# A change to a kernel

A Trainium2 kernel in Tile for eight cores. Each change is traced through the code before it is run; then its result is given, and at the end why.

## The inputs

From the reference program:

~~~python
kernel_name = 'mk_hybrid_d1_jaxref_r8_451470'
~~~

The reference program's inputs, by name, type and shape, before any split over the cores:

~~~text
L0_attn_a_X: bfloat16 [8, 256, 128]
L0_attn_a_Wq: bfloat16 [128, 256]
L0_attn_a_Wk: bfloat16 [128, 256]
L0_attn_a_Wv: bfloat16 [128, 256]
L0_attn_a_Wo: bfloat16 [256, 128]
L0_attn_a_lambda_q1: bfloat16 [16, 8]
L0_attn_a_lambda_k1: bfloat16 [16, 8]
L0_attn_a_lambda_q2: bfloat16 [16, 8]
L0_attn_a_lambda_k2: bfloat16 [16, 8]
L0_attn_a_rms_scale: bfloat16 [16]
L0_attn_b_Wq: bfloat16 [128, 128]
L0_attn_b_Wk: bfloat16 [128, 128]
L0_attn_b_Wv: bfloat16 [128, 128]
L0_attn_b_Wo: bfloat16 [128, 128]
L0_ffn_fc1_A: bfloat16 [32, 128, 64]
L0_ffn_fc1_B: bfloat16 [32, 64, 512]
L0_ffn_fc2_A: bfloat16 [32, 512, 64]
L0_ffn_fc2_B: bfloat16 [32, 64, 128]
L0_ffn_fc1_logits: bfloat16 [32]
L0_ffn_fc2_logits: bfloat16 [32]
~~~

## The kernel

This version passes the check below. Parts that the changes do not touch are left out, as marked.

~~~python
from contextlib import ExitStack
import numpy as np
from concourse import mybir, bass
F32 = mybir.dt.float32
BF = mybir.dt.bfloat16
ACT = mybir.ActivationFunctionType
ALU = mybir.AluOpType
AX = mybir.AxisListType
ET = mybir.EngineType
PSUM = bass.MemoryType.PSUM
CORES = ("core_a", "core_b", "hbm")
# ... lines 12 to 33 stand in the diff
        "L0_ffn_fc1_B": (None, None, CORES),
# ... lines 35 to 46 stand in the diff
        self.kind, self.shape, self.dt = kind, shape, dt
        self.ops = []
        self.slot = None
# ... lines 50 to 76 stand in the diff
                o.deps.append((buf.ops[0], 0.0))
            buf.ops.append(o)
# ... lines 79 to 84 stand in the diff
        while todo:
            o = todo.pop()
            yield o
            for d, _ in o.deps:
# ... lines 89 to 98 stand in the diff
        out = []
        for i in seq:
            o = self.ops[i]
            t = max([free.get(o.eng, 0.0)] + [d.end + l for d, l in o.deps])
            if o.buf is not None:
                t = max([t] + [e + self.LAT.get(g, 0.14) for g, e in o.buf.last.items() if g != o.eng])
                if o.alloc:
                    q = "e" if o.buf.slot == "r" else o.buf.slot
                    t = max(t, held.get(q, 0.0))
            o.start, o.end = t, t + (pe_time(t, o.dur) if o.eng == "PE" else o.dur)
            free[o.eng] = o.end
            if o.buf is not None:
                o.buf.last[o.eng] = o.end
                q = "e" if o.buf.slot == "r" else o.buf.slot
                held[q] = max(held.get(q, 0.0), o.end + 0.14)
            out.append(o)
        order = {o: i for i, o in enumerate(out)}
# ... lines 116 to 121 stand in the diff
            o.prio = o.dur + max([u.prio + l for u, l in o.users], default=0.0) + o.bonus
        left = {o: len(o.deps) for o in self.ops}
        ready = {o: 0.0 for o in self.ops}
        cand = [o for o in self.ops if not left[o]]
        free = {}
        held = {s: None for ss in slots.values() for s in ss}
        def slot_for(o):
            best = None
            for s in slots[o.buf.kind]:
                b = held["e" if s == "r" else s]
                if b is None:
                    t = 0.0
                elif b == "retired" or any(x.start is None for x in b.ops):
# ... lines 135 to 141 left out
        while cand:
# ... lines 143 to 155 left out
            t0, o0, _ = min(est, key=lambda e: (e[0], -e[1].prio))
# ... lines 157 to 180 left out
def fill_pe(plan, slots, emit):
# ... lines 182 to 208 left out
    fill = []
# ... lines 210 to 224 left out
def kernel(tc, ins, outs):
# ... lines 226 to 243 left out
    rlam, lgr, lgp, rrms = T([128, 4, 128], BF), T([128, 2, 32], BF), T([128, 2], BF), T([128, 1], BF)
    wo = T([128, 2, 128], BF)
# ... lines 246 to 252 left out
    with nc.allow_non_contiguous_dma(reason="small"):
        for i, n in enumerate(["L0_ffn_fc1_logits", "L0_ffn_fc2_logits"]):
            nc.sync.dma_start(out=lgr[:, i, :], in_=ins[n][:].partition_broadcast(128))
            nc.sync.dma_start(out=lgp[:, i:i + 1],
                              in_=ins[n][:].rearrange("(k o) -> k o", o=1).unsqueeze(1).to_broadcast([32, 4, 1]))
    nc.sync.dma_start(out=A1[:], in_=ins["L0_ffn_fc1_A"].rearrange("k i r -> i k r"))
    nc.sync.dma_start(out=B1[:], in_=ins["L0_ffn_fc1_B"].rearrange("k (a j) f -> (k a) j f", j=16))
    nc.sync.dma_start(out=wo[:], in_=ins["L0_attn_a_Wo"].rearrange("(m p) d -> p m d", p=128))
    for i, n in enumerate(["Wq", "Wk", "Wv", "Wo"]):
        nc.sync.dma_start(out=bw[i][:], in_=ins["L0_attn_b_" + n][:, :])
    nc.sync.dma_start(out=A2[:], in_=ins["L0_ffn_fc2_A"].rearrange("k i r -> i k r"))
    nc.sync.dma_start(out=B2[:], in_=ins["L0_ffn_fc2_B"].rearrange("k (a j) f -> (k a) j f", j=16))
    wz = T([128, 128], BF)
# ... lines 266 to 272 stand in the diff
    def psum_width(n):
        return 0.065 + 1.04e-3 * n
    def dve(dur, fn, deps=(), buf=None, bonus=0.0):
        return S.op("DVE", dur, fn, deps, buf, bonus)
    def pe(dur, fn, deps=(), buf=None, bonus=0.0, cols=None):
        o = S.op("PE", dur, fn, deps, buf, bonus)
        o.cols = cols
        return o
    acts = {}
    def act(key, dur, fn, deps=(), buf=None):
# ... lines 283 to 288 stand in the diff
        return S.op("D" + name, t, None)
    D = {n: arrive(n, t) for n, t in dict(x0=2.25, wq=2.8, wk=3.0, x1=3.4, wv=3.75, A1=8.3, B1=9.1, lg=5.5, wo=9.4,
                                          bw=10.2, lam=5.8, A2=11.6, B2=13.2).items()}
# ... lines 292 to 294 left out
    ident, tri, bd, sel = T([128, 128], BF), T([128, 128], BF), T([128, 16], BF), T([128, 4], F32)
    tri64, bdm = T([128, 64], BF), T([128, 16, 9], BF)
    selB, ntri = T([128, 4, 128], BF), T([128, 128], F32)
    Va = [T([128, 16, 17], BF) for t in range(2)]
    V2 = [T([128, 8, 17], BF) for t in range(2)]
    vb = [T([128, 16, 9], BF) for t in range(2)]
    gp = nc.gpsimd
    gp.memset(ident[:], 0.0)
    gp.affine_select(out=ident[:], in_=ident[:], compare_op=ALU.not_equal, fill=1.0, base=0,
                     pattern=[[-1, 128]], channel_multiplier=1)
# ... lines 305 to 308 left out
        gp.dma_start(out=rrms[:], in_=ins["L0_attn_a_rms_scale"][:].rearrange("(e o) -> e o", o=1)
                     .unsqueeze(0).to_broadcast([8, 16, 1]))
    gp.memset(bd[:], 1.0)
    gp.affine_select(out=bd[:], in_=bd[:], compare_op=ALU.is_ge, fill=0.0, base=0,
                     pattern=[[-8, 16]], channel_multiplier=1)
    gp.affine_select(out=bd[:], in_=bd[:], compare_op=ALU.is_ge, fill=0.0, base=7,
                     pattern=[[8, 16]], channel_multiplier=-1)
# ... lines 316 to 320 left out
    def k_tri():
        gp.memset(tri[:], 1.0)
        gp.affine_select(out=tri[:], in_=tri[:], compare_op=ALU.is_ge, fill=0.0, base=0,
                         pattern=[[1, 128]], channel_multiplier=-1)
# ... lines 325 to 328 left out
    c_tri = pool(0.75, k_tri, [(pool_t0, 0)], bonus=100)
    big = T([128, 4, 128], BF)
    def k_big():
        gp.memset(big[:], 0.0)
        gp.affine_select(out=big[:], in_=big[:], compare_op=ALU.is_ge, fill=-30000.0, base=0,
                         pattern=[[0, 4], [1, 128]], channel_multiplier=-1)
    c_big = pool(0.75, k_big, [c_tri], bonus=90)
    def k_late():
        gp.tensor_copy(tri64[0:64, :], tri[0:64, 0:64])
        gp.tensor_copy(tri64[64:128, :], tri[64:128, 64:128])
        gp.tensor_copy(bdm[:], bd[:].unsqueeze(2).to_broadcast([128, 16, 9]))
    c_late = pool(0.62, k_late, [c_tri])
    c_sel = dve(0.085, lambda: nc.vector.tensor_reduce(out=sel[:], in_=bd[:].rearrange("p (g j) -> p j g", j=4),
                                                       axis=AX.X, op=ALU.max), [c_bd], bonus=50)
    c_selB = pool(0.55, lambda: gp.tensor_copy(selB[:], sel[:].unsqueeze(2).to_broadcast([128, 4, 128])), [c_sel, c_tri])
    def k_ntri():
        gp.memset(ntri[:], 0.0)
        gp.affine_select(out=ntri[:], in_=ntri[:], compare_op=ALU.is_ge, fill=-1e30, base=0,
                         pattern=[[-1, 128]], channel_multiplier=1)
    pool(0.4, k_ntri, [c_tri])
    def layernorm_T(key, src, dst, dep, pooled=False, bonus=0.0, buf=None):
        st, mv, rs, xn = T([128, 6], F32), T([128, 2], F32), T([128, 1], F32), T([128, 128], BF)
# ... lines 351 to 357 stand in the diff
            a = act(key + "e", 0.1, lambda: nc.scalar.activation(out=rs[:], in_=rs[:], func=ACT.Exp, scale=-0.5), [a])
        a = dve(0.3, lambda: nc.vector.tensor_scalar(out=xn[:], in0=src(), scalar1=mv[:, 0:1], scalar2=rs[:],
# ... lines 360 to 366 stand in the diff
    def project(t, m, dep, on_act=False):
        ms_ = slice(m * 128, (m + 1) * 128)
        kb, qb = Buf("pj", [128, 128], F32), Buf("pj", [128, 128], F32)
        a = pe(0.06, lambda: nc.tensor.matmul(qb.t[:], lhsT=wq[:, ms_], rhs=xnT[:, t, :], start=True, stop=True),
# ... lines 371 to 389 stand in the diff
        mx, ld, lsm = T([128, 2], F32), T([128, 2, 33], F32), T([128, 2], F32)
        V = nc.vector
        m = dve(0.135, lambda: V.tensor_reduce(out=mx[:], in_=lgr[:], axis=AX.X, op=ALU.max), [D["lg"]])
        a = dve(0.135, lambda: V.tensor_sub(ld[:, :, 0:32], lgr[:], mx[:].unsqueeze(2).to_broadcast([128, 2, 32])), [m])
        b = dve(0.07, lambda: V.tensor_sub(ld[:, :, 32], lgp[:], mx[:]), [m])
        e = act("softmax", 0.15, lambda: nc.scalar.activation(out=ld[:], in_=ld[:], func=ACT.Exp), [a, b])
        a = dve(0.135, lambda: V.tensor_reduce(out=lsm[:], in_=ld[:, :, 0:32], axis=AX.X, op=ALU.add), [e])
        a = dve(0.08, lambda: V.reciprocal(lsm[:], lsm[:]), [a])
        return dve(0.07, lambda: V.tensor_mul(ew[:], ld[:, :, 32], lsm[:]), [a, e])
# ... lines 399 to 411 stand in the diff
    def pv(o, Ps, t, m, gh, ss):
        for i in range(2):
            for j in range(4):
                u = (gh * 2 + i) * 4 + j
                h, br = u // 2, u % 2
                for n, s in enumerate(ss):
                    v = V2[s][:, h, :] if (t == 1 and m == 1 and br == 1) else Va[s][:, m * 8 + h, :]
# ... lines 419 to 422 left out
    ndiag = [0]
    def attn_half(t, m, kq, vdeps):
        ob = Buf("o", [128, 512], F32)
        ob.spare = lambda t: t[:, 384:512]
        ss = list(range(t, -1, -1))
        last = None
        for gh in range(2):
            Ps, Pd = {}, []
            for s in ss:
                b = Buf("s", [128, 2, 512], F32)
                P = T([128, 2, 4, 128], BF, "P")
                if s == t:
                    ndiag[0] += 1
                on_pe = s == t and ndiag[0] in PE_MASKS
                def mm(b=b, s=s, gh=gh, on_pe=on_pe):
                    if on_pe:
                        for i in range(2):
                            nc.tensor.matmul(b.t[:, i, :], lhsT=ident[:], rhs=big[:], start=True, stop=False,
                                             skip_group_check=True)
                    for i in range(2):
                        g = gh * 2 + i
                        r = slice(32 * g, 32 * g + 32)
                        nc.tensor.matmul(b.t[:, i, :], lhsT=KT[m][s][r, :], rhs=QM[m][t][r, :, :],
                                         start=not on_pe, stop=True, tile_position=(32 * g, 0), skip_group_check=on_pe)
                a = pe(0.225 + (0.43 if on_pe else 0), mm, [kq[m, s][0], kq[m, t][1]] + ([c_big] if on_pe else []), b,
                       cols=256 + 1024 * on_pe)
                a = act(f"E{t}{m}{gh}{s}", 0.904, lambda b=b, P=P: nc.scalar.activation(
# ... lines 450 to 469 stand in the diff
        sq, on = T([128, 8, 16], F32), T([128, 128], BF)
        ms = ms0[:, m, :] if t == 0 else T([128, 8], F32)[:]
        a = dve(0.165, lambda: nc.vector.reciprocal(rec[:], oview(ob)[:, :, :, 16]), dep, ob)
        if not (t == 1 and m == 1):
# ... lines 474 to 485 stand in the diff
            return lambda r: attn_post2(r, c, t, m, oT, oc, ms, on)
        else:
            a = act(f"RMS{t}{m}l", 0.193, lambda: nc.scalar.activation(out=ms, in_=ms, func=ACT.Ln, bias=eps16[:]), [a])
            a = act(f"RMS{t}{m}e", 0.1, lambda: nc.scalar.activation(out=ms, in_=ms, func=ACT.Exp, scale=-0.5), [a])
        return attn_post2(a, c, t, m, oT, oc, ms, on)
    def rms_both(deps):
        a = act("RMS0l", 0.193, lambda: nc.scalar.activation(out=ms0[:], in_=ms0[:], func=ACT.Ln, bias=eps16[:]), deps)
        return act("RMS0e", 0.1, lambda: nc.scalar.activation(out=ms0[:], in_=ms0[:], func=ACT.Exp, scale=-0.5), [a])
# ... lines 494 to 504 stand in the diff
        V = nc.vector
        sm, pn, mxs, PT = safe_tiles
        for gh in range(2):
            for i in range(2):
                g = gh * 2 + i
                r = slice(32 * g, 32 * g + 32)
                b = Buf("s", [128, 2, 512], F32)
                scv = lambda b=b: b.t[:].rearrange("p a c -> p (a c)").rearrange("p (j w) -> p j w", j=4)
                def mm(scv=scv, r=r, g=g):
                    for j in range(4):
                        for s in range(t + 1):
                            nc.tensor.matmul(scv()[:, j, s * 128:(s + 1) * 128], lhsT=QM[m][t][r, j, :],
                                             rhs=KT[m][s][r, :], start=True, stop=True, tile_position=(32 * g, 0))
# ... lines 518 to 520 left out
                a = dve(0.6, lambda scv=scv: V.tensor_add(sm[:, :, t * 128:w], scv()[:, :, t * 128:w],
                                                          ntri[:].unsqueeze(1).to_broadcast([128, 4, 128])), [a], b)
                a = dve(1.1, lambda: V.tensor_reduce(out=mxs[:], in_=sm[:, :, 0:w], axis=AX.X, op=ALU.max), [a])
                a = dve(1.1, lambda: V.tensor_sub(sm[:, :, 0:w], sm[:, :, 0:w],
                                                  mxs[:].unsqueeze(2).to_broadcast([128, 4, w])), [a])
                a = act(f"X{t}{m}{gh}{i}", 0.9, lambda: nc.scalar.activation(
                    out=pn[:, :, 0:w], in_=sm[:, :, 0:w], func=ACT.Exp, scale=SC), [a])
                for s in range(t + 1):
                    bt = Buf("ps", [128, 4, 128], BF)
# ... lines 530 to 532 left out
                    a = pe(0.25, tr, [a], bt)
                    a = dve(0.6, lambda bt=bt, s=s, i=i: V.tensor_copy(PT[s][:, i], bt.t[:]), [a], bt)
                prev = a
# ... lines 536 to 542 stand in the diff
    def acc(t, lhsT, rhs, last=False):
        nc.tensor.matmul(res.t[:, t, :], lhsT=lhsT, rhs=rhs, start=False, stop=last, skip_group_check=True)
    def attn_out(t, oT, dep):
        def mm():
            for m in range(2):
                acc(t, oT[:, m, :], wos[:, m, :])
        return pe(0.115, mm, dep, res)
    W1, W2 = T([128, 8, 64], BF), T([128, 4, 128], BF)
    w1m = T([128, 64], BF)
    ccs = {}
    def compose(c_ew):
        A1T, A2T, w2f = T([128, 16, 128], BF), T([128, 16, 64], BF), T([64, 128], BF)
        A1v = A1[:].rearrange("i k r -> i (k r)").rearrange("i (p j) -> i j p", j=16)
        A2v = A2[:].rearrange("i k r -> i (k r)").rearrange("i (p j) -> i j p", j=16)
        ev = []
        for hf in range(2):
            b = Buf("ps", [128, 8, 128], BF)
            def tr(b=b, hf=hf):
# ... lines 561 to 586 stand in the diff
                tc.collective(replica_groups=[list(range(8))], shared_outs=[W1[:], W2[:]], sems=2))
            cc.remote_dma_broadcast_einops(W1[:], w1m[:], remote_sem=cc.sems[0], repeat="R p f -> S p R f")
        def send2():
            cc = ccs["cc"]
            for t in range(4):
                cc.remote_dma_broadcast_einops(W2[:, t, :], w2f[t:64:4, :], remote_sem=cc.sems[1],
                                               repeat="R q o -> S (R q) o")
# ... lines 594 to 598 left out
        s1 = pool(0.1, send1, [a1], bonus=20)
        s2 = pool(0.3, send2, [a2, s1], bonus=20)
        g1 = pool(0.05, wait1, [(s1, 1.7), s2])
        return g1, pool(0.05, wait2, [(s2, 1.7), g1])
    bT = T([128, 4, 128], BF)
    def prep_b():
        b = Buf("ps", [128, 4, 128], BF)
        def tr():
# ... lines 607 to 613 stand in the diff
        hb = Buf("o", [128, 512], F32)
        g = T([128, 4, 128], BF)
        hv = lambda: hb.t[:].rearrange("p (f k) -> p f k", f=4)
# ... lines 617 to 625 left out
        return pe(0.235, mm2, [a, dep2], res)
    kn = [T([128, 128], BF) for t in range(2)]
    def attn_b_qkv(t, xT3, dep, c_bT):
        pb = Buf("o", [128, 512], F32)
        pq = lambda: pb.t[:].rearrange("p (f k) -> p f k", f=4)
        def mm():
            for i in range(2):
                nc.tensor.matmul(pq()[:, i, :], lhsT=bT[:, i, :], rhs=xT3[:], start=True, stop=True)
            nc.tensor.matmul(pq()[:, 2, :], lhsT=xT3[:], rhs=bT[:, 1, :], start=True, stop=True)
            nc.tensor.matmul(pq()[:, 3, :], lhsT=xT3[:], rhs=bT[:, 2, :], start=True, stop=True)
        p = pe(0.225, mm, [dep, c_bT], pb)
        e, r, e2, r2 = T([128, 2, 128], F32), T([128, 2, 128], F32), T([128, 128], F32), T([128, 128], F32)
        qk, qm = T([128, 2, 128], BF), T([128, 4, 128], BF)
# ... lines 639 to 651 stand in the diff
        V = nc.vector
        St, Sd = {}, []
        for n in range(2):
            if t == 0 and n == 0:
                continue
            srcs = [(kn[0][:], vb[0][:])] if t == 1 else []
            dep = [prev["k"], prev["v"]] if t == 1 else []
            if n == 1:
                srcs.append((kn[t][0:64, :], vb[t][0:64]))
                dep += [c["k"], c["v"]]
            b = Buf("pl", [128, 144], F32)
# ... lines 663 to 665 left out
                                     start=(i == 0), stop=(i == len(srcs) - 1))
            a = pe(0.07 * len(srcs), mm, dep, b)
            St[n] = T([128, 144], BF)
# ... lines 669 to 675 stand in the diff
                    nc.tensor.matmul(ob.t[64 * n:64 * n + 64, 0:144], lhsT=qk[:, 0, 64 * n:64 * n + 64], rhs=St[n][:],
                                     start=True, stop=False, skip_group_check=True, tile_position=(0, 64 * n))
        od = [pe(0.07 * len(St), inter, Sd + [c["q"]], ob, cols=144 * len(St))]
        for gh in range(2):
            b = Buf("s", [128, 2, 512], F32)
            P = T([128, 2, 4, 64], BF)
            def mm(b=b, gh=gh):
                for i in range(2):
                    g = gh * 2 + i
                    rr = slice(32 * g, 32 * g + 32)
                    for n in range(2):
                        cs = slice(64 * n, 64 * n + 64)
                        nc.tensor.matmul(b.t[cs, i, 0:256], lhsT=qk[rr, 1, cs], rhs=qm[rr, :, cs], start=True, stop=True,
                                         tile_position=(32 * g, 64 * n))
            b.spare = lambda t: t[:, 1, 384:512]
            a = pe(0.225, mm, [c["q"], c["m"]], b, cols=256)
            sv = lambda b=b: b.t[:, :, 0:256].rearrange("p a (j q) -> p a j q", j=4)
            if gh == 0:
                a = dve(0.602, lambda P=P, sv=sv: V.tensor_mul(
                    P[:], sv(), tri64[:].unsqueeze(1).unsqueeze(1).to_broadcast([128, 2, 4, 64])), [a, c_late], b)
# ... lines 696 to 702 stand in the diff
                for i in range(2):
                    for j in range(4):
                        h = (gh * 2 + i) * 4 + j
                        for n in range(2):
                            cs = slice(64 * n, 64 * n + 64)
                            nc.tensor.matmul(ob.t[cs, h * 9:(h + 1) * 9], lhsT=P[cs, i, j, :], rhs=vb[t][cs, h, :],
                                             start=(n not in St), stop=True, skip_group_check=True,
                                             tile_position=(64 * n, 64 * n))
            od.append(pe(0.5, mm2, [a, c["v"], od[0]], ob, cols=72))
        obv = lambda: ob.t[:, 0:144].rearrange("p (h e) -> p h e", e=9)
        rec, on, oTb = T([128, 16], F32), T([128, 128], BF), T([128, 128], BF)
        a = dve(0.165, lambda: V.reciprocal(rec[:], obv()[:, :, 8]), od, ob)
        a = dve(0.202, lambda: V.tensor_mul(on[:].rearrange("p (h e) -> p h e", e=8), obv()[:, :, 0:8],
# ... lines 716 to 722 stand in the diff
        am, ab, bm = T([128, 2, 2], F32), T([128, 2], BF), T([1, 1], F32)
        ad = []
        for n, w in enumerate((wq, wkk)):
            b = Buf("pl", [128, 512], F32)
# ... lines 727 to 730 left out
            a = pe(0.225, mm, dep, b, bonus=-5)
            for m in range(2):
                ad.append(dve(0.33, lambda b=b, n=n, m=m: nc.vector.tensor_reduce(
                    out=am[:, n, m:m + 1], in_=b.t[:, m * 256:(m + 1) * 256], axis=AX.X,
                    op=ALU.max, apply_absolute_value=True), [a], b, bonus=-5))
        a = dve(0.07, lambda: nc.vector.tensor_mul(ab[:], am[:, 0, :], am[:, 1, :]), ad, bonus=-5)
# ... lines 737 to 744 left out
    oT = [T([128, 2, 128], BF) for t in range(2)]
    xT2, xT3, xT4 = ([T([128, 128], BF) for t in range(2)] for _ in range(3))
    yo = [T([128, 128], BF) for t in range(2)]
    yall = [T([128, 8, 128], BF) for t in range(2)]
    n0 = layernorm_T("A0", lambda: xbf[:, 0, :], xnT[:, 0, :], [D["x0"]], bonus=20)
    kq = {}
    kq[0, 0] = project(0, 0, n0, on_act=True)
    n1 = layernorm_T("A1", lambda: xbf[:, 1, :], xnT[:, 1, :], [D["x1"]], bonus=10)
    v0 = project_v(0, n0)
    kq[1, 0] = project(0, 1, n0)
    kq[0, 1] = project(1, 0, n1)
    v1 = project_v(1, n1)
    kq[1, 1] = project(1, 1, n1)
    ob00, d00 = attn_half(0, 0, kq, [v0])
# ... lines 759 to 768 stand in the diff
    got1, got2 = compose(c_ew)
    c_bT = prep_b()
    r0 = res_init([D["x0"], D["x1"], c_ident, rms0])
# ... lines 772 to 778 stand in the diff
    table("T1", GELU)
    f0 = ffn("G0", 0, xT2[0], [x2, got1], got2)
    f1 = ffn("G1", 1, xT2[1], [x21, got1], got2)
    table("T2", LNEXP)
    c3 = layernorm_T("C0", lambda: res.t[:, 0, :], xT3[0][:], [f0], buf=res)
    b0 = attn_b_qkv(0, xT3[0], c3, c_bT)
    c3 = layernorm_T("C1", lambda: res.t[:, 1, :], xT3[1][:], [f1], buf=res)
    b1 = attn_b_qkv(1, xT3[1], c3, c_bT)
    y0 = attn_b(0, b0, None)
    x40 = layernorm_T("D0", lambda: res.t[:, 0, :], xT4[0][:], [y0], pooled=True, buf=res)
    y1 = attn_b(1, b1, b0)
    x41 = layernorm_T("D1", lambda: res.t[:, 1, :], xT4[1][:], [y1], pooled=True, buf=res)
    table("T5", GELU)
# ... lines 792 to 798 stand in the diff
            for b in befores:
                acts[k].deps.append((acts[b], 0.0))
    TABLE1 = [k for k in acts if k[0] in "AE" or k in ("softmax", "lambda") or k[:3] == "RMS"]
# ... lines 802 to 805 left out
    after(TABLE3, "T2")
    after(["T5"], *TABLE3)
# ... lines 808 to 814 stand in the diff
            if o.alloc:
                b = o.buf
                if b.kind == "res":
                    psE.close()
# ... lines 819 to 825 stand in the diff
    sums.clear()
    res.ops, res.last = [], {}
# ... lines 828 to 831 left out
    for t in range(2):
        fin = []
        for m in range(2):
            ob, d = attn_half_safe(t, m, c)
            c = attn_post(ob, d, t, m, oT[t], None)
            if t == 0:
                fin.append(c)
# ... lines 839 to 849 left out
    for t in range(2):
# ... lines 851 to 854 left out
        c = layernorm_T(f"UD{t}", lambda t=t: res.t[:, t, :], xT4[t][:], [c], buf=res)
    table("U3", GELU)
    for t in range(2):
        c = ffn(f"UH{t}", t, xT4[t], [c], last=True)
        c = dve(0.198, lambda t=t: nc.vector.tensor_copy(yo[t][:], res.t[:, t, :]), [c], res)
    order = list(acts.values())
    for a, b in zip(order, order[1:]):
        b.deps.append((a, 0.0))
    again = S.run({"s": ["s0", "s1"], "o": ["o0", "o1"], "ps": ["m"], "pl": ["m"], "res": ["r"], "-": ["e"]})
    with tc.If(safe < 1, preferred_fallthrough_block=False):
        for o in again:
# ... lines 866 to 872 stand in the diff
        for t in range(2):
            cc.wait_inc(cc.sems[t], 16, acquire=[yall[t][:]])
            nc.sync.dma_start(out=out[:, t * 128:(t + 1) * 128, :].rearrange("b p d -> p b d"), in_=yall[t][:])
    es.close()
~~~

## The check

Each version is built for the chip and then run in the instruction-level simulator with its race detector on. The run must end, and the outputs must be finite and agree with the reference within bounds. A version can fail by a data race, a semaphore race, a deadlock, NaN or inf, wrong values, a read of memory that it has not written, or a refusal by the build. The simulator fills memory that was never written with NaN and refuses most reads of bytes that still belong to an earlier tile. Tile gives a tile its slot at its first write; tiles of one tag take their slots in the order in which the code first writes them, while other ready work may be reordered; a deadlock over slots is found when the kernel is built.

## Change 1, to the kernel above

~~~diff
--- before.py
+++ after.py
@@ -12,22 +12,23 @@
 LNEXP = "natural_log_exp_and_others"
 GELU = "gelu_apprx_tanh_and_others"
 SEQ = [
-    0, 1, 2, 3, 4, 5, 6, 7, 8, 9, 10, 11, 12, 13, 14, 15, 22, 19, 23, 24, 25, 26, 33, 27, 34, 28, 35, 29, 16, 40,
-    36, 32, 42, 30, 31, 37, 17, 60, 45, 38, 56, 61, 43, 71, 39, 44, 46, 41, 50, 47, 57, 20, 79, 48, 72, 21, 51,
-    278, 73, 53, 49, 80, 58, 76, 54, 106, 74, 279, 77, 82, 280, 129, 18, 64, 52, 59, 62, 130, 137, 83, 78, 66, 55,
-    75, 81, 138, 132, 65, 90, 131, 118, 91, 63, 92, 67, 135, 133, 119, 93, 84, 68, 275, 85, 94, 69, 136, 86, 148,
-    110, 276, 87, 95, 70, 149, 277, 88, 140, 107, 134, 141, 139, 89, 281, 111, 143, 96, 142, 146, 151, 144, 152,
-    153, 104, 154, 147, 155, 145, 105, 97, 150, 156, 101, 157, 98, 108, 162, 158, 163, 102, 99, 282, 109, 112, 164,
-    114, 283, 165, 284, 166, 100, 103, 167, 159, 120, 168, 113, 121, 180, 160, 169, 115, 161, 170, 122, 116, 171,
-    123, 172, 124, 125, 173, 174, 175, 126, 176, 127, 117, 128, 177, 181, 178, 182, 179, 184, 183, 185, 188, 187,
-    186, 189, 204, 205, 190, 206, 191, 207, 192, 208, 193, 194, 209, 195, 210, 211, 198, 217, 196, 214, 197, 201,
-    199, 203, 213, 202, 219, 200, 212, 242, 220, 266, 218, 223, 221, 226, 215, 244, 224, 222, 227, 216, 225, 243,
-    228, 247, 245, 250, 248, 246, 229, 251, 249, 252, 230, 253, 231, 232, 254, 233, 255, 234, 256, 235, 257, 236,
-    258, 237, 259, 238, 260, 261, 239, 262, 240, 241, 263, 267, 264, 268, 265, 270, 269, 271, 273, 272, 274,
+    0, 1, 2, 3, 4, 5, 6, 7, 8, 9, 10, 11, 12, 13, 14, 15, 22, 19, 23, 24, 25, 26, 33, 27, 34, 28, 35, 29, 16, 43,
+    36, 30, 32, 42, 44, 31, 45, 37, 21, 60, 64, 17, 38, 56, 61, 66, 39, 40, 65, 278, 41, 20, 46, 275, 280, 57, 47,
+    76, 62, 48, 279, 50, 49, 52, 77, 79, 58, 51, 104, 55, 80, 132, 71, 277, 59, 276, 133, 18, 129, 72, 63, 281, 53,
+    75, 78, 130, 54, 137, 84, 81, 118, 138, 90, 131, 135, 119, 67, 146, 73, 68, 136, 74, 69, 82, 91, 83, 70, 134,
+    85, 105, 147, 140, 86, 139, 141, 92, 87, 143, 151, 110, 93, 152, 144, 88, 153, 148, 142, 94, 106, 149, 89, 145,
+    154, 95, 111, 155, 150, 107, 156, 112, 162, 157, 163, 96, 158, 97, 164, 98, 108, 101, 165, 113, 166, 99, 102,
+    159, 120, 167, 100, 282, 103, 109, 160, 168, 180, 121, 169, 114, 161, 115, 122, 170, 171, 123, 283, 172, 284,
+    124, 173, 125, 174, 175, 116, 126, 176, 127, 117, 177, 128, 178, 181, 179, 184, 182, 185, 183, 187, 186, 188,
+    204, 189, 205, 190, 206, 191, 207, 192, 208, 193, 194, 209, 195, 210, 211, 198, 196, 214, 197, 199, 201, 219,
+    212, 202, 200, 217, 203, 215, 213, 220, 266, 223, 218, 216, 221, 242, 244, 224, 222, 226, 245, 227, 225, 243,
+    228, 247, 250, 248, 246, 229, 251, 249, 252, 230, 253, 231, 232, 254, 233, 255, 234, 235, 256, 257, 236, 237,
+    258, 238, 259, 260, 261, 239, 262, 240, 241, 263, 267, 264, 268, 265, 270, 269, 271, 273, 272, 274,
 ]
-SLOT = """m e o0 o0 o1 m e m e o0 e e s1 m s0 s1 o1 s0 m e o0 o0 o0 e o1 e r o1 s0 s0
-    m s1 s1 s1 s0 o1 s1 s0 o0 m s1 o0 m o0 m s0 o0 m o0 s1 s0 m m o1 m o1 s0 s1 o1 o0
-    m o1 o1 o1 s0""".split()
+SLOT = """m m e o1 m o0 o1 e m m o1 o1 s1 m s0 s0 o0 s1 o0 o1 e m m o0 e o1 r o0 s1 s0
+    o1 s1 s0 s1 s0 o1 s0 s1 o0 m s0 o1 m s1 o0 o1 m s0 m s1 s0 m s1 o1 o0 o0 s1 s0 o1 s0
+    m o1 o0 o1 s1""".split()
+ALT = "010001100000110001111110000100000110020002000001011001110100010001"
 def input_shard_spec():
     return {
         "L0_attn_a_X": (CORES, None, None),
@@ -35,12 +36,12 @@
         "L0_ffn_fc2_A": (None, CORES, None),
     }
 class Op:
-    __slots__ = ("eng", "dur", "fn", "deps", "buf", "bonus", "idx", "prio", "start", "end", "users", "alloc", "plan", "cols")
+    __slots__ = ("eng", "dur", "fn", "deps", "buf", "bonus", "idx", "prio", "start", "end", "users", "alloc", "plan", "cols", "alts")
     def __init__(self, eng, dur, fn, deps, buf, bonus):
         self.eng, self.dur, self.fn, self.deps, self.buf, self.bonus = eng, dur, fn, deps, buf, bonus
         self.start = None
         self.users = []
-        self.cols = None
+        self.cols = self.alts = None
         self.alloc = False
 class Buf:
     def __init__(self, kind, shape, dt):
@@ -50,27 +51,21 @@
         self.t = None
         self.last = {}
         self.spare = None
+        self.spare_adds = False
 class Plan:
     LAT = {"PE": 0.20}
     def __init__(self):
         self.ops = []
         self.seq = {}
-    def op(self, eng, dur, fn, deps=(), buf=None, bonus=0.0, ordered=False):
+    def op(self, eng, dur, fn, deps=(), buf=None, bonus=0.0):
         dl = []
         for d in deps:
             if d is None:
                 continue
             if (d[0] if isinstance(d, tuple) else d).plan is not self:
                 continue
-            if isinstance(d, tuple):
-                dl.append(d)
-            else:
-                dl.append((d, 0.02 if (d.eng == eng == "PE") else self.LAT.get(d.eng, 0.14)))
-        if ordered and eng in self.seq:
-            dl.append((self.seq[eng], 0.0))
+            dl.append(d if isinstance(d, tuple) else (d, None))
         o = Op(eng, dur, fn, dl, buf, bonus)
-        if ordered:
-            self.seq[eng] = o
         if buf is not None:
             o.alloc = not buf.ops
             if buf.ops:
@@ -79,6 +74,8 @@
         o.idx, o.plan = len(self.ops), self
         self.ops.append(o)
         return o
+    def lat(self, d, o):
+        return 0.02 if d.eng == o.eng == "PE" else self.LAT.get(d.eng, 0.14)
     def topo(self):
         n = {o: len(o.users) for o in self.ops}
         todo = [o for o in self.ops if not n[o]]
@@ -89,10 +86,15 @@
                 n[d] -= 1
                 if not n[d]:
                     todo.append(d)
-    def replay(self, seq, slot):
+    def replay(self, seq, slot, alt):
         bufs = {}
         free, held = {}, {}
+        alt = iter(alt)
         for o in self.ops:
+            if o.alts:
+                o.eng, o.dur = o.alts[int(next(alt))]
+        for o in self.ops:
+            o.deps = [(d, self.lat(d, o) if l is None else l) for d, l in o.deps]
             if o.buf is not None and o.alloc:
                 o.buf.slot = slot[len(bufs)]
                 bufs[o.buf] = True
@@ -116,6 +118,7 @@
         return sorted(out, key=lambda o: (o.start, order[o]))
     def run(self, slots):
         for o in self.ops:
+            o.deps = [(d, self.lat(d, o) if l is None else l) for d, l in o.deps]
             for d, l in o.deps:
                 d.users.append((o, l))
         for o in self.topo():
@@ -266,7 +269,7 @@
     nc.vector.memset(wz[:], 0.0)
     def warm(n, r):
         t = r.spare(r.t) if isinstance(r, Buf) else pools[r].tile([128, 128], F32, name="b_" + r)[:]
-        fresh = r is not res
+        fresh = not (isinstance(r, Buf) and r.spare_adds)
         for i in range(n):
             nc.tensor.matmul(t, lhsT=wz[:], rhs=wz[:], start=fresh, stop=fresh, skip_group_check=True)
     S = Plan()
@@ -283,6 +286,25 @@
         assert key not in acts, key
         acts[key] = S.op("ACT", dur, fn, deps, buf, 0.0)
         return acts[key]
+    def either(alts, fn, deps=(), buf=None, bonus=0.0):
+        o = S.op(alts[0][0], alts[0][1], fn, deps, buf, bonus)
+        o.alts = alts
+        return o
+    def copy_to(e, dst, src):
+        if e == "ACT":
+            nc.scalar.activation(out=dst, in_=src, func=ACT.Copy)
+        else:
+            (nc.vector if e == "DVE" else nc.gpsimd).tensor_copy(dst, src)
+    def scale_to(e, dst, src, sc):
+        if e == "ACT":
+            nc.scalar.activation(out=dst, in_=src, func=ACT.Copy, scale=sc)
+        else:
+            (nc.vector if e == "DVE" else nc.gpsimd).tensor_scalar_mul(dst, src, sc)
+    def vec(e):
+        return nc.vector if e == "DVE" else nc.gpsimd
+    C128 = [("DVE", 0.131), ("ACT", 0.158)]
+    C128F = [("DVE", 0.198), ("ACT", 0.158)]
+    TT128 = [("DVE", 0.202), ("POOL", 0.41)]
     def pool(dur, fn, deps=(), buf=None, bonus=0.0):
         return S.op("POOL", dur, fn, deps, buf, bonus)
     def arrive(name, t):
@@ -351,7 +373,7 @@
         a = dve(0.2, lambda: nc.vector.bn_stats(out=st[:], in_=src()), dep, buf, bonus)
         a = m = dve(0.075, lambda: nc.vector.bn_aggr(out=mv[:], in_=st[:]), [a], None, bonus)
         if pooled:
-            a = dve(0.07, lambda: nc.vector.tensor_scalar_add(rs[:], mv[:, 1:2], 1e-5), [a], None, bonus)
+            a = either([("DVE", 0.07), ("POOL", 0.19)], lambda e: vec(e).tensor_scalar_add(rs[:], mv[:, 1:2], 1e-5), [a], None, bonus)
             a = pool(0.51, lambda: gp.tensor_tensor(out=rs[:], in0=rs[:], in1=mhalf[:, 0:1], op=ALU.pow), [a], None, bonus)
         else:
             a = act(key + "l", 0.19, lambda: nc.scalar.activation(out=rs[:], in_=mv[:, 1:2], func=ACT.Ln, bias=eps5[:]), [a])
@@ -360,7 +382,7 @@
                                                      op0=ALU.subtract, op1=ALU.mult), [a, m], buf, bonus)
         b = Buf("pj" if key[0] == "A" else "ps" if key == "B0" else "pl", [128, 128], BF)
         a = pe(0.06, lambda: nc.tensor.transpose(out=b.t[:], in_=xn[:], identity=ident[:]), [a, c_ident], b, bonus)
-        return dve(0.131, lambda: nc.vector.tensor_copy(dst, b.t[:]), [a], b, bonus)
+        return either(C128, lambda e: copy_to(e, dst, b.t[:]), [a], b, bonus)
     xnT = T([128, 2, 128], BF)
     QM = [[T([128, 4, 128], BF) for t in range(2)] for m in range(2)]
     KT = [[T([128, 128], BF) for t in range(2)] for m in range(2)]
@@ -371,19 +393,22 @@
                [dep, D["wq"]], qb, bonus=BQ[t, m])
         c = pe(0.06, lambda: nc.tensor.matmul(kb.t[:], lhsT=wkk[:, ms_], rhs=xnT[:, t, :], start=True, stop=True),
                [dep, D["wk"]], kb, bonus=BQ[t, m])
-        if on_act:
-            k = act(f"KT{m}{t}", 0.16, lambda: nc.scalar.activation(out=KT[m][t][:], in_=kb.t[:], func=ACT.Copy), [c], kb)
-        else:
-            k = dve(0.198, lambda: nc.vector.tensor_copy(KT[m][t][:], kb.t[:]), [c], kb, bonus=BQ[t, m])
-        q = dve(0.602, lambda: nc.vector.tensor_mul(QM[m][t][:], qb.t[:].unsqueeze(1).to_broadcast([128, 4, 128]),
-                                                    sel[:].unsqueeze(2).to_broadcast([128, 4, 128])), [a, c_sel], qb, bonus=BQ[t, m])
+        k = either(C128F, lambda e: copy_to(e, KT[m][t][:], kb.t[:]), [c], kb, bonus=BQ[t, m])
+        def masked(e):
+            if e == "DVE":
+                nc.vector.tensor_mul(QM[m][t][:], qb.t[:].unsqueeze(1).to_broadcast([128, 4, 128]),
+                                     sel[:].unsqueeze(2).to_broadcast([128, 4, 128]))
+            else:
+                for j in range(4):
+                    scale_to(e, QM[m][t][:, j, :], qb.t[:], sel[:, j:j + 1])
+        q = either([("DVE", 0.602), ("ACT", 0.64)], masked, [a, c_sel], qb, bonus=BQ[t, m])
         return k, q
     BQ = {(0, 0): 60, (0, 1): 40, (1, 0): 10, (1, 1): 0}
     def project_v(t, dep):
         b = Buf("pj", [128, 256], F32)
         a = pe(0.115, lambda: nc.tensor.matmul(b.t[:], lhsT=xnT[:, t, :], rhs=wv[:], start=True, stop=True),
                [dep, D["wv"]], b, bonus=20)
-        return dve(0.331, lambda: nc.vector.tensor_copy(Va[t][:, :, 0:16], b.t[:].rearrange("p (h e) -> p h e", e=16)),
+        return either([("DVE", 0.331), ("ACT", 0.264)], lambda e: copy_to(e, Va[t][:, :, 0:16], b.t[:].rearrange("p (h e) -> p h e", e=16)),
                    [a, c_tri], b, bonus=20)
     nlam, wos, ew = T([128, 16], F32), T([128, 2, 128], BF), T([128, 2], F32)
     def softmax_params():
@@ -399,13 +424,13 @@
     def lambda_params():
         lp, pr, rs4 = T([128, 2, 128], F32), T([128, 32], F32), T([128, 1], F32)
         V = nc.vector
-        a = pool(0.75, lambda: gp.tensor_mul(lp[:], rlam[:, 0::2, :], rlam[:, 1::2, :]), [D["lam"]])
+        a = either([("POOL", 0.62), ("DVE", 0.335)], lambda e: vec(e).tensor_mul(lp[:], rlam[:, 0::2, :], rlam[:, 1::2, :]), [D["lam"]])
         a = dve(0.335, lambda: V.tensor_reduce(out=pr[:], in_=lp[:].rearrange("p t (h d) -> p (t h) d", d=8),
                                                axis=AX.X, op=ALU.add), [a])
         a = act("lambda", 0.13, lambda: nc.scalar.activation(out=pr[:], in_=pr[:], func=ACT.Exp), [a])
         n = dve(0.085, lambda: V.scalar_tensor_tensor(out=nlam[:], in0=pr[:, 16:32], scalar=-0.8, in1=pr[:, 0:16],
                                                       op0=ALU.add, op1=ALU.subtract), [a])
-        w = pool(0.75, lambda: gp.tensor_scalar(out=wos[:], in0=wo[:], scalar1=rrms[:], scalar2=0.8,
+        w = either([("POOL", 0.45), ("DVE", 0.2)], lambda e: vec(e).tensor_scalar(out=wos[:], in0=wo[:], scalar1=rrms[:], scalar2=0.8,
                                              op0=ALU.mult, op1=ALU.mult), [D["wo"], D["lam"]])
         return n, w
     SC = float(1.0 / np.sqrt(8.0))
@@ -450,20 +475,19 @@
                     out=P[:], in_=b.t[:].rearrange("p a (j q) -> p a j q", j=4), func=ACT.Exp, scale=SC), [a], b)
                 if s == t and not on_pe:
                     Pv = P[:].rearrange("p a j q -> p (a j) q")
-                    if ndiag[0] in POOL_MASKS:
-                        a = pool(1.033, lambda Pv=Pv: gp.affine_select(
-                            out=Pv, in_=Pv, compare_op=ALU.is_ge, fill=0.0, base=0,
-                            pattern=[[0, 8], [1, 128]], channel_multiplier=-1), [a, c_tri], bonus=1.0)
-                    else:
-                        a = dve(0.602, lambda Pv=Pv: nc.vector.tensor_mul(
-                            Pv, Pv, tri[:].unsqueeze(1).to_broadcast([128, 8, 128])), [a, c_tri])
+                    def mask(e, Pv=Pv):
+                        if e == "POOL":
+                            gp.affine_select(out=Pv, in_=Pv, compare_op=ALU.is_ge, fill=0.0, base=0,
+                                             pattern=[[0, 8], [1, 128]], channel_multiplier=-1)
+                        else:
+                            nc.vector.tensor_mul(Pv, Pv, tri[:].unsqueeze(1).to_broadcast([128, 8, 128]))
+                    a = either([("DVE", 0.602), ("POOL", 1.033)], mask, [a, c_tri], bonus=1.0)
                 Ps[s] = P
                 Pd.append(a)
             last = pe(0.04 + 0.22 * len(ss), lambda Ps=Ps, gh=gh: pv(oview(ob), Ps, t, m, gh, ss), Pd + vdeps, ob, cols=272 * len(ss))
             lasts.append(last)
         return ob, list(lasts[-2:])
     lasts = []
-    POOL_MASKS = (1, 5, 7)
     PE_MASKS = (3, 4, 6, 8)
     def attn_post(ob, dep, t, m, oT, c_nlam, pooled=True, parts=None):
         rec, o2, oc = T([128, 2, 8], F32), T([128, 2, 8, 16], F32), T([128, 8, 16], F32)
@@ -474,12 +498,13 @@
             a = dve(0.077, lambda: nc.vector.tensor_mul(rec[:, 1, :], rec[:, 1, :], nlam[:, m * 8:(m + 1) * 8]), [a, c_nlam])
         a = dve(0.335, lambda: nc.vector.tensor_mul(o2[:], oview(ob)[:, :, :, 0:16],
                                                     rec[:].unsqueeze(3).to_broadcast([128, 2, 8, 16])), [a], ob)
-        if t == 0:
-            c = pool(0.355, lambda: gp.tensor_add(oc[:], o2[:, 0], o2[:, 1]), [a])
-            a = pool(0.355, lambda: gp.tensor_mul(sq[:], oc[:], oc[:]), [c])
-        else:
-            c = dve(0.202, lambda: nc.vector.tensor_add(oc[:], o2[:, 0], o2[:, 1]), [a])
-            a = dve(0.202, lambda: nc.vector.tensor_mul(sq[:], oc[:], oc[:]), [c])
+        c = either(TT128, lambda e: vec(e).tensor_add(oc[:], o2[:, 0], o2[:, 1]), [a])
+        def square(e):
+            if e == "ACT":
+                nc.scalar.activation(out=sq[:], in_=oc[:], func=ACT.Square)
+            else:
+                vec(e).tensor_mul(sq[:], oc[:], oc[:])
+        a = either(TT128 + [("ACT", 0.2)], square, [c])
         a = dve(0.202, lambda: nc.vector.tensor_reduce(out=ms, in_=sq[:], axis=AX.X, op=ALU.add), [a])
         if t == 0:
             sums.append(a)
@@ -494,11 +519,11 @@
     ms0 = T([128, 2, 8], F32)
     sums = []
     def attn_post2(a, c, t, m, oT, oc, ms, on):
-        a = dve(0.202, lambda: nc.vector.tensor_mul(on[:].rearrange("p (h e) -> p h e", e=16), oc[:],
+        a = either(TT128, lambda e: vec(e).tensor_mul(on[:].rearrange("p (h e) -> p h e", e=16), oc[:],
                                                     ms.unsqueeze(2).to_broadcast([128, 8, 16])), [a, c])
         b = Buf("ps", [128, 128], BF)
         a = pe(0.06, lambda: nc.tensor.transpose(out=b.t[:], in_=on[:], identity=ident[:]), [a], b)
-        return dve(0.131, lambda: nc.vector.tensor_copy(oT[:, m, :], b.t[:]), [a], b)
+        return either(C128, lambda e: copy_to(e, oT[:, m, :], b.t[:]), [a], b)
     def attn_half_safe(t, m, prev):
         ob = Buf("o", [128, 512], F32)
         w = (t + 1) * 128
@@ -536,7 +561,7 @@
             prev = pe(0.5, lambda gh=gh: pv(oview(ob), PT, t, m, gh, range(t + 1)), [prev], ob)
         return ob, [prev]
     res = Buf("res", [128, 4, 128], F32)
-    res.spare = lambda t: t[:, 3, :]
+    res.spare, res.spare_adds = (lambda t: t[:, 3, :]), True
     def res_init(dep):
         return pe(0.115, lambda: nc.tensor.matmul(res.t[:, 0:2, :], lhsT=ident[:], rhs=xbf[:], start=True, stop=False,
                                                  skip_group_check=True), dep, res)
@@ -561,26 +586,26 @@
                 for j in range(8):
                     nc.tensor.transpose(out=b.t[:, j, :], in_=A1v[:, hf * 8 + j, :], identity=ident[:])
             a = pe(0.47, tr, [D["A1"], c_ident], b)
-            ev.append(dve(0.658, lambda b=b, hf=hf: nc.vector.tensor_scalar_mul(
-                A1T[:, hf * 8:(hf + 1) * 8, :], b.t[:], ew[:, 0:1]), [a, c_ew], b))
+            ev.append(either([("DVE", 0.658), ("ACT", 0.904)], lambda e, b=b, hf=hf: scale_to(
+                e, A1T[:, hf * 8:(hf + 1) * 8, :], b.t[:], ew[:, 0:1]), [a, c_ew], b))
         b2 = Buf("ps", [128, 64], F32)
         def mm1():
             for j in range(16):
                 nc.tensor.matmul(b2.t[:], lhsT=A1T[:, j, :], rhs=B1[:, j, :], start=(j == 0), stop=(j == 15))
         a = pe(0.5, mm1, ev + [D["B1"]], b2)
-        a1 = dve(0.131, lambda: nc.vector.tensor_copy(w1m[:], b2.t[:]), [a], b2)
+        a1 = either([("DVE", 0.131), ("ACT", 0.105)], lambda e: copy_to(e, w1m[:], b2.t[:]), [a], b2)
         b3 = Buf("ps", [128, 16, 64], BF)
         def tr2():
             for j in range(16):
                 nc.tensor.transpose(out=b3.t[:, j, :], in_=A2v[:, j, :], identity=ident[0:64, 0:64])
         a = pe(0.55, tr2, [D["A2"], c_ident], b3, cols=512)
-        a = dve(0.658, lambda: nc.vector.tensor_scalar_mul(A2T[:], b3.t[:], ew[:, 1:2]), [a, c_ew], b3)
+        a = either([("DVE", 0.658), ("ACT", 0.904)], lambda e: scale_to(e, A2T[:], b3.t[:], ew[:, 1:2]), [a, c_ew], b3)
         b4 = Buf("ps", [64, 128], F32)
         def mm2():
             for j in range(16):
                 nc.tensor.matmul(b4.t[:], lhsT=A2T[:, j, :], rhs=B2[:, j, :], start=(j == 0), stop=(j == 15))
         a = pe(0.95, mm2, [a, D["B2"]], b4)
-        a2 = dve(0.198, lambda: nc.vector.tensor_copy(w2f[:], b4.t[:]), [a], b4)
+        a2 = either(C128F, lambda e: copy_to(e, w2f[:], b4.t[:]), [a], b4)
         def send1():
             ccs["es"] = ExitStack()
             cc = ccs["cc"] = ccs["es"].enter_context(
@@ -607,7 +632,7 @@
             for i in range(4):
                 nc.tensor.transpose(out=b.t[:, i, :], in_=bw[i][:], identity=ident[:])
         a = pe(0.225, tr, [D["bw"], c_ident], b)
-        return dve(0.331, lambda: nc.vector.tensor_copy(bT[:], b.t[:]), [a], b)
+        return either([("DVE", 0.331), ("ACT", 0.478)], lambda e: copy_to(e, bT[:], b.t[:]), [a], b)
     def table(key, name, dep=()):
         return act(key, 1.283, lambda: nc.scalar.preload_act_table_set(name), dep)
     def ffn(key, t, xT, dep, dep2=None, last=False):
@@ -639,13 +664,18 @@
         V = nc.vector
         a = act(f"q{t}", 0.264, lambda: nc.scalar.activation(out=e[:], in_=pq()[:, 0:2, :], func=ACT.Exp), [p], pb)
         a2 = act(f"k{t}", 0.158, lambda: nc.scalar.activation(out=e2[:], in_=pq()[:, 2, :], func=ACT.Exp), [p], pb)
-        b = dve(0.331, lambda: V.tensor_scalar_max(r[:], pq()[:, 0:2, :], 0.0), [p], pb)
+        def relu(e, dst, src):
+            if e == "ACT":
+                nc.scalar.activation(out=dst, in_=src, func=ACT.Relu)
+            else:
+                V.tensor_scalar_max(dst, src, 0.0)
+        b = either([("DVE", 0.331), ("ACT", 0.264)], lambda e: relu(e, r[:], pq()[:, 0:2, :]), [p], pb)
         q = dve(0.335, lambda: V.scalar_tensor_tensor(out=qk[:], in0=e[:], scalar=1.0, in1=r[:], op0=ALU.min, op1=ALU.add), [a, b])
-        m = dve(0.335, lambda: V.tensor_mul(qm[:], qk[:, 0:1, :].to_broadcast([128, 4, 128]), selB[:]), [q, c_selB])
-        b2 = act(f"r{t}", 0.158, lambda: nc.scalar.activation(out=r2[:], in_=pq()[:, 2, :], func=ACT.Relu), [p], pb)
+        m = either([("DVE", 0.335), ("POOL", 1.1)], lambda e: vec(e).tensor_mul(qm[:], qk[:, 0:1, :].to_broadcast([128, 4, 128]), selB[:]), [q, c_selB])
+        b2 = either(C128F, lambda e: relu(e, r2[:], pq()[:, 2, :]), [p], pb)
         k = dve(0.202, lambda: V.scalar_tensor_tensor(out=kn[t][:], in0=e2[:], scalar=1.0, in1=r2[:], op0=ALU.min, op1=ALU.add), [a2, b2])
-        v = act(f"v{t}", 0.158, lambda: nc.scalar.activation(out=vb[t][:, :, 0:8], in_=pq()[:, 3, :].rearrange("p (h e) -> p h e", e=8),
-                                                           func=ACT.Copy), [p, c_tri], pb)
+        v = either(C128F, lambda e: copy_to(e, vb[t][:, :, 0:8], pq()[:, 3, :].rearrange("p (h e) -> p h e", e=8)),
+                   [p, c_tri], pb)
         return dict(qk=qk, qm=qm, q=q, m=m, k=k, v=v)
     def attn_b(t, c, prev):
         qk, qm = c["qk"], c["qm"]
@@ -669,7 +699,8 @@
             Sd.append(dve(0.219, lambda b=b, n=n: V.tensor_mul(St[n][:], b.t[:], bdm[:].rearrange("p h e -> p (h e)")),
                           [a, c_late], b))
         ob = Buf("o", [128, 512], F32)
-        ob.spare = lambda t: t[:, 384:512]
+        if t == 1:
+            ob.spare, ob.spare_adds = (lambda t: t[:, 384:512]), True
         def inter():
             for n in range(2):
                 if n in St:
@@ -696,7 +727,7 @@
             else:
                 Pr = T([128, 2, 4, 64], BF)
                 a = act(f"c{t}", 0.478, lambda Pr=Pr, sv=sv: nc.scalar.activation(out=Pr[:], in_=sv(), func=ACT.Copy), [a], b)
-                a = dve(0.335, lambda P=P, Pr=Pr: V.tensor_mul(
+                a = either([("DVE", 0.335), ("POOL", 1.1)], lambda e, P=P, Pr=Pr: vec(e).tensor_mul(
                     P[:].rearrange("p a j q -> p (a j) q"), Pr[:].rearrange("p a j q -> p (a j) q"),
                     tri64[:].unsqueeze(1).to_broadcast([128, 8, 64])), [a, c_late])
             def mm2(P=P, gh=gh):
@@ -716,7 +747,12 @@
                                             rec[:].unsqueeze(2).to_broadcast([128, 16, 8])), [a], ob)
         b = Buf("pl", [128, 128], BF)
         a = pe(0.06, lambda: nc.tensor.transpose(out=b.t[:], in_=on[:], identity=ident[:]), [a], b)
-        a = dve(0.131, lambda: V.tensor_scalar_add(oTb[:], b.t[:], 1e-12), [a], b)
+        def plus(e):
+            if e == "ACT":
+                nc.scalar.activation(out=oTb[:], in_=b.t[:], func=ACT.Copy, bias=1e-12)
+            else:
+                V.tensor_scalar_add(oTb[:], b.t[:], 1e-12)
+        a = either(C128, plus, [a], b)
         return pe(0.06, lambda: acc(t, oTb[:], bT[:, 3, :]), [a], res)
     flag = T([1, 1], mybir.dt.int32)
     def score_bound(dep):
@@ -759,10 +795,11 @@
     c_ew = softmax_params()
     c_nlam, c_wos = lambda_params()
     ob01, d01 = attn_half(0, 1, kq, [v0])
+    c_v2 = []
     for t in range(2):
-        c_v2 = pool(0.355, lambda t=t: gp.tensor_mul(V2[t][:, :, 0:16], Va[t][:, 8:16, 0:16],
+        c_v2.append(either([("POOL", 0.41), ("DVE", 0.202)], lambda e, t=t: vec(e).tensor_mul(V2[t][:, :, 0:16], Va[t][:, 8:16, 0:16],
                                                      nlam[:, 8:16].unsqueeze(2).to_broadcast([128, 8, 16])),
-                    [c_nlam, v0, v1])
+                    [c_nlam, v0, v1]))
     fin = [attn_post(ob00, d00, 0, 0, oT[0], c_nlam), attn_post(ob01, d01, 0, 1, oT[0], c_nlam)]
     rms0 = rms_both(sums)
     oT0 = [f(rms0) for f in fin]
@@ -772,7 +809,7 @@
     r0a = attn_out(0, oT[0], oT0 + [c_wos, r0])
     x2 = layernorm_T("B0", lambda: res.t[:, 0, :], xT2[0][:], [r0a], pooled=True, buf=res)
     ob10, d10 = attn_half(1, 0, kq, [v0, v1])
-    ob11, d11 = attn_half(1, 1, kq, [v0, v1, c_v2])
+    ob11, d11 = attn_half(1, 1, kq, [v0, v1] + c_v2)
     oT1 = [attn_post(ob10, d10, 1, 0, oT[1], c_nlam), attn_post(ob11, d11, 1, 1, oT[1], c_nlam)]
     r1a = attn_out(1, oT[1], oT1 + [c_wos, r0])
     x21 = layernorm_T("B1", lambda: res.t[:, 1, :], xT2[1][:], [r1a], pooled=True, buf=res)
@@ -792,7 +829,7 @@
     f0 = ffn("H0", 0, xT4[0], [x40], last=True)
     f1 = ffn("H1", 1, xT4[1], [x41], last=True)
     for t, f in ((0, f0), (1, f1)):
-        dve(0.198, lambda t=t: nc.vector.tensor_copy(yo[t][:], res.t[:, t, :]), [f], res)
+        either(C128F, lambda e, t=t: copy_to(e, yo[t][:], res.t[:, t, :]), [f], res)
     score_bound([n0, n1])
     def after(keys, *befores):
         for k in keys:
@@ -808,7 +845,7 @@
     after(["H0", "H1"], "T5")
     slots = {"s": ["s0", "s1"], "o": ["o0", "o1", "m"], "ps": ["m", "e", "o0", "o1"], "pj": ["m", "e", "o1", "o0"],
              "pl": ["m", "o0", "o1", "s1", "s0"], "res": ["r"]}
-    plan = S.replay(SEQ, SLOT)
+    plan = S.replay(SEQ, SLOT, ALT)
     plan = fill_pe(plan, slots, warm)
     with tc.manual_schedule(engines={ET.PE, ET.Activation, ET.DVE, ET.Pool}):
         for o in plan:
@@ -819,7 +856,7 @@
                     pools["r"] = es.enter_context(tc.tile_pool(name="ps_r", bufs=1, space=PSUM))
                 b.t = pools[b.slot].tile(b.shape, b.dt, name="b_" + b.slot)
             if o.fn is not None:
-                o.fn()
+                o.fn(o.eng) if o.alts else o.fn()
     safe = nc.values_load(flag[0:1, 0:1], min_val=0, max_val=1)
     S = Plan()
     acts.clear()
@@ -866,7 +903,7 @@
             if o.alloc and o.buf is not res:
                 o.buf.t = pools[o.buf.slot].tile(o.buf.shape, o.buf.dt, name="b_" + o.buf.slot)
             if o.fn is not None:
-                o.fn()
+                o.fn(o.eng) if o.alts else o.fn()
     with tc.collective(replica_groups=[list(range(8))], shared_outs=[yall[0][:], yall[1][:]], sems=2) as cc:
         for t in range(2):
             cc.remote_dma_broadcast_einops(yall[t][:], yo[t][:], remote_sem=cc.sems[t], repeat="R p f -> S p R f")
~~~

### Trace

**Step 1. The hunks in order.**
- SEQ, SLOT: new op order and new bank per PSUM buffer; ALT: 66 digits, new.
- Op/Buf: fields `alts`, `spare_adds`. Plan: latency resolved late by `lat`; `ordered` removed; `replay` takes `alt`.
- `warm`: `fresh` follows `spare_adds`.
- Helpers `either`, `copy_to`, `scale_to`, `vec`; then many copies, masks and products become engine-selectable.
- `attn_b` spare only for t=1, additive; `c_v2` becomes a list; `o.fn(o.eng)` at both emit points; keys `KT`, `r`, `v` leave `acts`.

**Step 2. Does ALT have exactly one digit per `either`?** In creation order: A0 1, project(0,0) 2, A1 1, v0 1, project(0,1) 2, project(1,0) 2, v1 1, project(1,1) 2 makes 12. attn_half(0,0) has masks 1 and 2 (14), lambda 2 (16), V2 2 (18), posts (0,0) and (0,1) 4 (22), their `attn_post2` 4 (26), compose 5 (31), prep_b 1 (32), B0 2 (34), masks 5 and 7 (36), posts (1,0) and (1,1) 8 (44), B1 2 (46), C0 1, qkv0 4, C1 1, qkv1 4 (56), attn_b0 2, D0 2, attn_b1 2, D1 2 (64), yo 2 (66). The string also has 66 digits. Its two 2s stand at positions 38 and 42, which are the `square` ops of t=1, the only ones with three alternatives. No index runs off.

**Step 3. Can GpSimd get a PSUM operand?** POOL alternatives exist for `rs`/`mv`, `lp`, `wos`, `P` masks, `oc`/`o2`/`sq`, `on`, `qm`, `V2`, `Pr`. All come from `T(...)`, SBUF tiles. Every op reading `b.t`, `qb.t`, `kb.t`, `pq()` offers only DVE or ACT. The Trainium skill forbids GpSimd in PSUM; nothing here breaks that.

**Step 4. Are the ACT forms right?** Chosen: 6 (KT copy), 7 (`masked`: four Copy with `scale=sel[:, j:j+1]`), 28 (`scale=ew[:, 0:1]`), Relu and Copy in qkv, `plus` with `bias=1e-12`. ACTIVATE computes func(scale*in+bias) with scale as a [128,1] pointer or immediate, so results match the DVE forms. For `masked`, QM[:, j, :] = q * sel[:, j], the same product as the broadcast multiply. The skill names relu and copy as fillers of every table set. Square is not named there, but at 38 and 42 it runs in the first table phase, and a missing set would bring an added load rather than a wrong function.

**Step 5. Closures.** In `attn_b_qkv`, `e` is a tile, and the lambdas take a parameter `e`; the STT lambda without a parameter still sees the tile. Loop lambdas bind `b=b, hf=hf`, `Pv=Pv`, `P=P, Pr=Pr`, `t=t`. `plus` reads `b`, last assigned to the transpose buffer. Each callable accepts one engine argument. The fallback keeps `alts[0]`, set in `either`, and is called with it.

**Step 6. Late latencies.** `(d, None)` is replaced in `replay` and in `run` before any `d.end + l`. `after` appends 0.0 explicitly.

**Step 7. SLOT against creation order.** SLOT has 65 entries. Counting allocs gives 62 through H1, then score_bound's two printed `pl` buffers, and one more if the omitted tail (lines 737 to 744) holds one. `res` is number 27, entry `r`. Correct alignment.

**Step 8. Does SEQ allocate a bank before its last tenant's final op?** Numbering backward from yo at 273 and 274: D1 259-265, attn_b1 242-258, D0 235-241, attn_b0 220-234, qkv1 211-219, attn11 140-150, attn10 129-139, res_init 120, compose 104-117, attn00 56-63.
- m: 27,28 / 29,32 / 40,41 / 47,48 / 50,51 / 59,63,84,86 / 106,107 / 108,109 / 170. SEQ has 86 before 106, and 109 before 170.
- e then r: 30,31 / 46,49 / 104,105 / 112,113 / 120. SEQ has `113, 166, 99, 102, 159, 120`.
- o0: 42,45 / 275-277 / 78..92 / 110,111 / 99,100 / 160,161 / 127. In order.
- o1: 43,44 / 38,39 / 278-280 / 52,55 / 53,54 / 118,119 / 134..153 / 145..163 / 102. In order.
- s0: 60,61 / 76,77 / 132,133 / 137,138 / 146,147 / 143,144. 147 precedes 143. s1: 56,57 / 79,80 / 129,130 / 135,136 / 140,141 / 148,149 / 282. In order.
- Late: pb of qkv1 (m: 211-214, 217, 219) all precede 222; 245 precedes 246; 227 precedes 250.
`held` then pushes each new tenant after the old one's end, so no tile order cycles.

**Step 9. The P tiles.** New exp order 61, 57, 77, 80, 133, 130, 138, 136, 147, 141, 144, 149 against pv 59, 63, 78, 81, 134, 139, 145, 150 gives at most four live P tiles in SEQ order. The earlier SEQ also reaches four (61, 57, 80, 77 before 59). Their tags and the buffer count are in omitted lines.

**Step 10. The additive spare.** For t=1 `St` holds n=0 and n=1, so `inter` issues `start=True` on partitions 0-63 and 64-127, clearing the bank's bits in all quadrants; `mm2` then has `start=(n not in St)` False and adds. A warm with `start=True` in between would clear those bits and lose the sum; now `fresh` is False, and zeros land in columns 384:512 beyond 144. Those bits are clear after `inter`, so the first warm overwrites and never adds to NaN. For t=0 the spare is gone. `res` stays additive; attention halves stay fresh, where starting anew clears bits but keeps finished data.

**Step 11. Ordering and leftovers.** `c_v2` now lists both V2 writers, needed since digit 17 is POOL and 18 DVE. GpSimd chains (19-23) are elementwise on the same partitions. TABLE3 sits in omitted lines; the printed TABLE1 filters existing `acts`, and the removed keys do not fit it.

**Step 12. Weighing.** No fault followed from the printed lines. The riskiest new access is the zero matmul into the open t=1 accumulator bank, closed by `fresh = not (isinstance(r, Buf) and r.spare_adds)`. Remaining doubt lies in the P tiles' slots and omitted lines. The forecast is a pass.

Verdict before the run: it passes the check (chance of passing: 83 in 100).

### Result

The version passed the check.

## Why change 1 passed

A near version read memory that it had not written, or went out of bounds:

~~~text
concourse.bass_interp.WorkerFailure: Worker process crashed during simulation: 1 (exit code 1), 2 (exit code 1), 3 (exit code 1), 4 (exit code 1), 5 (exit code 1), 6 (exit code 1), 7 (exit code 1), 8 (exit code 1)
Worker 1 raised RuntimeError: Attempt to read data for psum tensor b_m_907 (id: 64) accessed memory that's potentially conflicting with
- b_m_869 (line 856, id: 58)
(The other workers' errors are in this exception's `raised`, and on stderr.)
~~~

From that version to this one:

~~~diff
--- before.py
+++ after.py
@@ -700,5 +700,6 @@
                           [a, c_late], b))
         ob = Buf("o", [128, 512], F32)
-        ob.spare, ob.spare_adds = (lambda t: t[:, 384:512]), True
+        if t == 1:
+            ob.spare, ob.spare_adds = (lambda t: t[:, 384:512]), True
         def inter():
             for n in range(2):
~~~

The most fragile place is the filler matmul that `warm` adds to an `attn_b` bank. For t=1, `St` holds n=0 and n=1, so `inter` issues `start=True` on partitions 0-63 and 64-127. That clears every quadrant's bits, so an additive filler on columns 384:512 overwrites there, while the sums in columns 0:144 keep their bits.

For t=0, `if t == 0 and n == 0: continue` leaves only n=1. `inter` then opens partitions 64-127 alone, and 0-63 wait for the `start=True` of `mm2`. An additive filler in between finds old bits on 0-63 and adds to the previous tenant's bytes. A fresh filler would instead clear the bits that `mm2` needs on 64-127. So until that `mm2` t=0 can take neither kind, and `if t == 1:` removes both.

The near version lacks that line, and its message is a read of `b_m_907` over `b_m_869`. The printed `SLOT` puts the t=0 `ob` in `m`, after `pb` of `attn_b_qkv(1, ...)`, and the t=1 `ob` in `o0`, so those are likely the two tiles. The filler's exact place is not printed.

The rule is a skill page's: a matmul without `first_mm` adds where the bit is set, and a `first_mm` matmul clears bits only in the quadrants that it writes. The ownership check is the message's. In the earlier passing kernel a filler there would have had `start=True` and so read nothing.

The trace in hindsight. Step 10 decided it: for t=1 it shows `inter` clearing both halves before an additive filler. For t=0 it says only "the spare is gone", never why the half-opened bank needs that, and step 12 names `fresh` rather than `if t == 1:` as the closing line.

Step 2 has one false phrase: "the only ones with three alternatives". `TT128 + [("ACT", 0.2)]` is built for all four `square` ops, those of t=0 at digits 20 and 22 included. The 66 digits, the 2s at 38 and 42, the 65 slots, `r` at 27 and the four live P tiles recount correctly.

Steps 9 and 11 leaned on left-out lines (P slots, `TABLE3`). The pass settles both for the build and simulator; a chip was not run.

To carry over. When filler matmuls without `start` are put into a PSUM bank in use, check for each loop case that an earlier `start=True` there has covered every quadrant the filler writes, the case that skips part of the opening matmuls included.
